# A change to a kernel

A Trainium2 kernel in raw Bass. Each change is traced through the code before it is run; then its result is given, and at the end why.

## The kernel

This version passes the check below. Parts that the changes do not touch are left out, as marked.

~~~python
from contextlib import ExitStack
import math
import numpy as np
import concourse.bass as bass
from concourse import mybir
F32 = mybir.dt.float32
F32R = mybir.dt.float32r
U8 = mybir.dt.uint8
U32 = mybir.dt.uint32
I32 = mybir.dt.int32
ALU = mybir.AluOpType
ACT = mybir.ActivationFunctionType
AX = mybir.AxisListType
P = 128
HEADS = 16
EPS = 1e-5
CLIP = 50.0
TOP = 2
def xattn_moe(nc, x, ctx, mask, W_q, W_k, W_v, W_o, gate_w, w1, w2, out):
    B, SQ, D = x.shape
    SK = ctx.shape[1]
    E, _, F = w1.shape
    DH = D // HEADS
    TILES = -(-SK // P)
    FULL = SK // P
    TAIL = SK - FULL * P
    GROUPS = 4
    HG = HEADS // GROUPS
    GQ = HG * SQ
# ... lines 30 to 42 stand in the diff
    KEYS = [cols.stop - cols.start for cols in KEY_COLS]
    SCALE = 1.0 / math.sqrt(DH)
# ... lines 45 to 48 left out
    QB = 4
    NQ = QB * SQ
    QSTEPS = B // QB
    DVE_NORMS = 4
    FC = F // P
    CAP = B * SQ
    ROW = D + 2
    TOKEN, HOME, WEIGHT = 0, D, D + 1
    NB = 8
    YCHUNKS = 8
    YB = B // YCHUNKS
    YPOOL = YB // 4
# ... lines 61 to 90 stand in the diff
        engine.sem_inc(told, 1)
    es = ExitStack()
    with es:
        def sb(name, shape, dt=F32):
            return es.enter_context(nc.sbuf_tensor(name, shape, dt))
        def ps(name, shape):
            return es.enter_context(nc.psum_tensor(name, shape, F32))
        def sem(name):
            return es.enter_context(nc.semaphore(name))
        ident = sb("ident", [P, P])
# ... lines 101 to 105 left out
        mask_rows = sb("mask_rows", [B, SQ])
        mask_f = sb("mask_f", [SQ, B])
        w_turned = sb("w_turned", [P, 4, P])
# ... lines 109 to 112 left out
        xT = xT_and_ctx[:, 0:B * SQ]
# ... lines 114 to 116 left out
        ctxT = sb("ctxT", [P, TILES * P])
        k_full = sb("k_full", [P, KSTEPS, KC * P])
        q_full = sb("q_full", [P, SQ])
        k_hi = sb("k_hi", [P, TILES * P], F32R)
        k_lo = sb("k_lo", [P, TILES * P], F32R)
# ... lines 122 to 131 stand in the diff
        attnT = sb("attnT", [P, SQ])
# ... lines 133 to 135 left out
        rows = sb("rows", [SQ, TOP, ROW])
        zT = sb("zT", [P, SQ])
        gate_sb = sb("gate_sb", [P, E])
        logits = sb("logits", [SQ, E])
# ... lines 140 to 149 left out
        chosen = sb("chosen", [SQ, E])
        place = sb("place", [SQ, E])
# ... lines 152 to 155 left out
        base = sb("base", [SQ, E])
        before = sb("before", [SQ, SQ])
        ones = sb("ones", [SQ, SQ])
# ... lines 159 to 179 left out
        tile_in = [values[:, n * ROW:(n + 1) * ROW] for n in range(NB)]
        tile_out = [ctx_nat[1][:, n, :] for n in range(NB)]
        tile_home = [sb(f"tile_home{n}", [P, 1], U32) for n in range(NB)]
# ... lines 183 to 195 stand in the diff
        ctx_turned = sem("ctx_turned")
        ctxT_ready = sem("ctxT_ready")
        keys_projected = sem("keys_projected")
        mask_cast = sem("mask_cast")
        mask_in_psum = sem("mask_in_psum")
        mask_ready = sem("mask_ready")
        cleared = sem("cleared")
        ident_ready = sem("ident_ready")
        o_cleared = sem("o_cleared")
# ... lines 205 to 212 left out
        xT_in_psum = sem("xT_in_psum")
        xT_ready = sem("xT_ready")
        q_spread = sem("q_spread")
        q_stack_cleared = sem("q_stack_cleared")
        q_hi_ready = sem("q_hi_ready")
# ... lines 218 to 224 stand in the diff
        k_stacked = [sem(f"k_stacked{k}") for k in range(KSTEPS)]
        scores_ready = sem("scores_ready")
        exp_ready = sem("exp_ready")
        probs_ready = sem("probs_ready")
        pv_done = sem("pv_done")
# ... lines 230 to 236 left out
        gate_loaded = sem("gate_loaded")
# ... lines 238 to 247 left out
        place_ready = sem("place_ready")
# ... lines 249 to 265 left out
        tileT_ready = sem("tileT_ready")
# ... lines 267 to 280 left out
        dve_passed = sem("dve_passed")
# ... lines 282 to 287 stand in the diff
                engine.wait_ge(y_loaded[c], 16 * TOP)
                arithmetic.tensor_tensor(x_all[:, cols, :], x_all[:, cols, :], y_all[0][:, cols, :], ALU.add
                                         ).then_inc(first_added, 1)
                engine.wait_ge(first_added, c + 1)
# ... lines 292 to 295 left out
        def _(sp):
            def load_ctx(b, p):
                sp.dma_start(ctx_nat[p][:, 0:FULL, :],
                             ctx[b, 0:FULL * P, :].rearrange("(p t) d -> p t d", t=FULL)
                             ).then_inc(ctx_loaded[p], 16)
                sp.dma_start(ctx_nat[p][0:TAIL, FULL, :], ctx[b, FULL * P:SK, :]
                             ).then_inc(ctx_loaded[p], 16)
            for n, w in enumerate((W_q, W_k, W_v, W_o)):
                sp.dma_start(w_nat[:, n, :], w).then_inc(w_loaded, 16)
# ... lines 305 to 310 left out
            sp.dma_start(gate_sb[:], gate_w).then_inc(gate_loaded, 16)
# ... lines 312 to 316 left out
            def stack_keys(p, b):
                for k in range(KSTEPS):
                    sp.wait_ge(k_split, KSTEPS * b + k + 1)
# ... lines 320 to 397 left out
        def _(pool):
# ... lines 399 to 457 left out
            def route(f):
# ... lines 459 to 461 left out
                for k in range(TOP):
                    nc.gpsimd.indirect_dma_start(
                        out=expert_rows[0:E * CAP, :], out_offset=bass.IndirectOffsetOnAxis(ap=row_atu[:, k:k + 1], axis=0),
                        in_=rows[:, k, :], in_offset=None).then_inc(rows_sent, 16)
# ... lines 466 to 492 left out
        def _(pe):
            def turn_ctx(into, p, k):
                for j in range(KC):
                    n = P if k * KC + j < FULL else TAIL
                    last = nc.tensor.transpose(into[:, j * P:j * P + n], ctx_nat[p][0:n, k * KC + j, :],
                                               ident[0:n, 0:n])
                return last
# ... lines 500 to 510 stand in the diff
                                            w_turned[:, WV, :], start=True, stop=True)
                return last
            def turn_tokens(into, r):
                pe.wait_ge(normed_ready, QB * (r + 1))
                for j in range(QB):
# ... lines 516 to 565 stand in the diff
                last.then_inc(scores_ready, 1)
# ... lines 567 to 600 stand in the diff
            pe.wait_ge(q_stacked, QD)
            pe.wait_ge(k_stacked[0], KD)
            score_chunk(0, 0)
            def attend(i, p, b, last_one):
                for c in range(CHUNKS):
                    if c + 1 < CHUNKS:
# ... lines 607 to 613 stand in the diff
                        pe.wait_ge(q_stacked, QD * (b + 2))
# ... lines 615 to 628 stand in the diff
                                pe.wait_ge(o_cleared, 1)
# ... lines 630 to 636 stand in the diff
            with pe.Fori(1, B // 2 - 1) as i:
                attend(i, 0, 2 * i, False)
                attend(i, 1, 2 * i + 1, False)
            attend(B // 2 - 1, 0, B - 2, False)
# ... lines 641 to 658 stand in the diff
                pe.wait_ge(w1_ready, t + 1)
# ... lines 660 to 666 stand in the diff
            def down(t, n):
                expert = pe.value_load(table[0:1, 0, bass.ds(t, 1)], min_val=0, max_val=E - 1)
                pe.wait_ge(hidden_ready, t + 1)
# ... lines 670 to 676 stand in the diff
            turn_tile(0, 0, 0)
            def tile(t, n, i):
                if not (isinstance(t, int) and t == NT - 1):
# ... lines 680 to 690 left out
        @block.scalar
# ... lines 692 to 726 stand in the diff
            for step, (name, k) in enumerate(ALONE):
# ... lines 728 to 749 stand in the diff
            attend(1)
            with act.Fori(1, B // 2 - 1) as i:
                attend(2 * i)
                attend(2 * i + 1)
# ... lines 754 to 772 stand in the diff
                if not (isinstance(t, int) and t == NT - 1):
# ... lines 774 to 780 left out
            tile(NT - 1, 0)
# ... lines 782 to 820 stand in the diff
                    dve.wait_ge(x_loaded[r], 16)
                for b in range(r * QB, (r + 1) * QB):
                    ins = nc.vector.bn_stats(stats[:, b, :], x_all[:, b, :])
                ins.then_inc(stats_ready, 1)
# ... lines 825 to 827 left out
                ins.then_inc(moments_ready, 1)
            def first_norm(r):
                dve.wait_ge(rstd_ready, r + 1)
                for j in range(QB):
                    b = r * QB + j
                    nc.vector.tensor_scalar(normed[r][:, j, :], x_all[:, b, :], moments[:, b, 0:1],
                                            rstd[:, b:b + 1], ALU.subtract, ALU.mult).then_inc(normed_ready, 1)
            dve.wait_ge(mask_loaded, 16)
            nc.vector.tensor_copy(mask_rows[:], mask_u8[:]).then_inc(mask_cast, 1)
# ... lines 837 to 842 left out
            for r in range(2, QSTEPS):
# ... lines 844 to 854 stand in the diff
            nc.vector.tensor_copy(first_row[:], base_i[0:1, :]).then_inc(ids_step, 1)
            nc.vector.tensor_copy(home[:], home_i[:]).then_inc(homes_next, 1)
            nc.vector.tensor_copy(tile_no[:], tile_i[:]).then_inc(ids_step, 1)
# ... lines 858 to 871 stand in the diff
                for h in range(2):
                    dst = attn[:].rearrange("q (g s h d) -> q s h g d", g=GROUPS, s=2, h=2)[:, :, h, :, :]
                    r = rden[:].rearrange("q (s h) g -> q s h g", s=2)[:, :, h, :]
# ... lines 875 to 891 stand in the diff
                carry_wait(dve, dve_passed)
                nc.vector.bn_aggr(moments1[:], stats1[:]).then_inc(moments1_ready, 1)
            def norm_tokens(f):
# ... lines 895 to 897 left out
                for k in range(TOP):
# ... lines 899 to 908 stand in the diff
                carry_wait(dve, dve_passed)
                nc.vector.max_index(top_at[:], top8[:], logits[:]).then_inc(top_at_ready, 1)
                nc.vector.tensor_tensor(gate_diff[:], top8[:, 1:2], top8[:, 0:1], ALU.subtract
                                        ).then_inc(gate_diff_ready, 1)
            def pick(f):
# ... lines 914 to 916 left out
                nc.vector.tensor_tensor(picks[:], expert_ids[:].unsqueeze(1).broadcast_to([SQ, TOP, E]),
                                        top_atf[:].unsqueeze(2).broadcast_to([SQ, TOP, E]), ALU.is_equal
# ... lines 919 to 933 stand in the diff
                dve.wait_ge(weight_ready, f + 1)
                nc.vector.tensor_tensor(rows[:, 1, WEIGHT:WEIGHT + 1], rows[:, 0, WEIGHT:WEIGHT + 1], gate_exp[:],
                                        ALU.mult).then_inc(weights_ready, 1)
                dve.wait_ge(place_of_ready, f + 1)
# ... lines 938 to 952 stand in the diff
                        take_sums(b - 1)
                    if c >= 1:
# ... lines 955 to 968 stand in the diff
# ... lines 969 to 974 left out
# ... lines 975 to 981 stand in the diff
                    pick(B - 1)
            step = 0
            def chain(ins):
                nonlocal step
# ... lines 986 to 992 stand in the diff
            chain(nc.vector.tensor_copy(tiles_of[:], tiles_s[:]))
            nc.vector.tensor_scalar(unused[:], tiles_of[:], -1.0, float(CAP // P), ALU.mult, ALU.add
# ... lines 995 to 1021 left out
            def take_home(t, n, i):
                dve.wait_ge(tile_loaded[n], 16 * (i + 1))
                if not isinstance(t, int) or t >= NB:
                    dve.wait_ge(y_sent[n], 16 * i)
# ... lines 1026 to 1032 stand in the diff
                if not (isinstance(t, int) and t == NT - 1):
# ... lines 1034 to 1068 left out
~~~

## The check

Each version is built for the chip and then run in the instruction-level simulator with its race detector on. The run must end, and the outputs must be finite and agree with the reference within bounds. A version can fail by a data race, a semaphore race, a deadlock, NaN or inf, wrong values, a read of memory that it has not written, or a refusal by the build. The simulator fills memory that was never written with NaN and refuses most reads of bytes that still belong to an earlier tile. The race detector takes semaphore waits and drains, with what follows from them, as order. Queue order serves between TensorE's matmuls and transposes, except in the row-tile case below; on another engine it does not order a compute instruction's write after an earlier compute instruction's read, whatever the distance. It also counts as data races, when nothing orders them, two engines on one PSUM bank and 32-partition quadrant, reads included; two matmuls from different row tiles of one tiling mode into one bank and quadrant; and two Pool instructions in which different Q7 cores both read or both write the same 16 partitions, the cores being counted from each operand's start partition. A wait on an engine's compute instruction covers its earlier compute instructions. Most reads of SBUF or PSUM bytes last written under another tensor's name are refused, padding included.

## Change 1, to the kernel above

~~~diff
--- before.py
+++ after.py
@@ -30,13 +30,14 @@
     PAIRS = HEADS // 2
     VW = 2 * DH + 1
     PQ = 2 * SQ
-    CB = 3
-    CHUNKS = TILES * GROUPS // CB
-    RING = 8
-    LAST_CHUNK = [(t * GROUPS + GROUPS - 1) // CB for t in range(TILES)]
+    UNITS = [3, 2, 3, 2, 3, 2, 3, 2, 2, 2] * 2
+    CHUNKS = len(UNITS)
+    FIRST_UNIT = [sum(UNITS[:c]) for c in range(CHUNKS)]
+    RING = CHUNKS // 2
+    RING_UNITS = FIRST_UNIT[RING]
+    SB0, SB1 = 3, 2
     HALVES = 2 * TILES
-    LAG = 2
-    HALF_AT = [4 * (h // 6) + LAG + (2, 2, 2, 4, 4, 4)[h % 6] for h in range(HALVES)]
+    HALF_AT = [5, 5, 6, 6, 8, 8] + [10] * 6 + [12, 15, 15, 15, 18, 18, 20, 20] + [22] * 4
     KC = 4
     KSTEPS = TILES // KC
     KEY_COLS = [slice(k * KC * P, min((k + 1) * KC * P, SK)) for k in range(KSTEPS)]
@@ -61,30 +62,44 @@
     NOWHERE = 1 << 20
     NT = (TOP * B * SQ + E * (P - 1)) // P
     assert (NT - 1) % NB == 0 and CAP % P == 0
-    assert CHUNKS == 16 and TILES == 12 and B % 2 == 0 and D == P
+    assert sum(UNITS) == TILES * GROUPS and 2 * RING_UNITS == TILES * GROUPS
+    assert max(UNITS[0::2]) <= SB0 and max(UNITS[1::2]) <= SB1
+    assert TILES == 12 and B % 2 == 0 and D == P
     PREPARE = [("query", 0)]
     for k in range(KSTEPS):
         PREPARE += [("turn", k), ("key", k)]
     PREPARE += [("value", k) for k in range(KSTEPS)]
     FINISH = [("heads", 0), ("queries", 0), ("project", 0), ("tokens", 0), ("gate", 0), ("rank", 0)]
-    STEPS = (PREPARE[1:7] + FINISH[:3] + PREPARE[:1] + PREPARE[7:8] + FINISH[3:5] + PREPARE[8:] + FINISH[5:])
+    STEPS = [("turn", 0), ("turn", 1), ("key", 0), ("key", 1), ("heads", 0), ("query", 0), ("queries", 0),
+             ("turn", 2), ("project", 0), ("key", 2), ("value", 0), ("tokens", 0), ("gate", 0), ("value", 1),
+             ("value", 2), ("rank", 0)]
+    STEP_AT = [0, 1, 2, 4, 4, 5, 8, 8, 9, 10, 12, 12, 13, 14, 17, 19]
     IN_LAST = [s in FINISH for s in STEPS]
     ALONE = PREPARE[7:9] + [("first query", n) for n in range(2)] + PREPARE[9:]
     FIRST_STEPS = [s if s in PREPARE else ("norm", QSTEPS - len(FINISH) + FINISH.index(s)) for s in STEPS]
-    assert len(STEPS) == CHUNKS and QSTEPS - len(FINISH) == 2
-    PROJECTED, GATED = STEPS.index(("project", 0)), STEPS.index(("gate", 0))
-    def scratch_step(b, c):
-        if isinstance(b, int) and b == B - 1:
-            c = sum(IN_LAST[:c])
-        return len(STEPS) * b + len(ALONE) + c
+    assert len(STEPS) == len(STEP_AT) and len(STEPS) % 2 == 0 and QSTEPS - len(FINISH) == 2
+    PROJECTED, GATED = [STEP_AT[STEPS.index((name, 0))] for name in ("project", "gate")]
+    def scratch_step(b, n):
+        return len(STEPS) * b + len(ALONE) + n
+    def scratch_use(b, n):
+        use = len(ALONE) + n
+        return use % 2, len(STEPS) // 2 * b + use // 2
     def planned(b, c):
-        if isinstance(b, int) and b == 0:
-            return FIRST_STEPS[c]
-        if isinstance(b, int) and b == B - 1 and not IN_LAST[c]:
-            return None, 0
-        return STEPS[c]
-    def last_tile(c):
-        return (c * CB + CB - 1) // GROUPS
+        first = isinstance(b, int) and b == 0
+        last = isinstance(b, int) and b == B - 1
+        steps = [n for n in range(len(STEPS)) if STEP_AT[n] == c and (not last or IN_LAST[n])]
+        return [((FIRST_STEPS if first else STEPS)[n], sum(IN_LAST[:n]) if last else n) for n in steps]
+    NEEDS = {("queries", 0): ("heads", 0), ("project", 0): ("queries", 0), ("gate", 0): ("tokens", 0)}
+    NEEDS.update({("key", k): ("turn", k) for k in range(KSTEPS)})
+    def needed_use(step, b):
+        if step not in NEEDS:
+            return None
+        n = STEPS.index(NEEDS[step])
+        return scratch_use(b, sum(IN_LAST[:n]) if isinstance(b, int) and b == B - 1 else n)
+    def chunk_of(unit):
+        return max(c for c in range(CHUNKS) if FIRST_UNIT[c] <= unit)
+    def last_tile_under(c):
+        return (FIRST_UNIT[c] + UNITS[c] - 1 - RING_UNITS) // GROUPS
     def later(b, least=1):
         return not isinstance(b, int) or b >= least
     def carry_wait(engine, told):
@@ -122,10 +137,10 @@
         k_stack = [sb(f"k_stack{p}", [P, GROUPS, TILES * P], F32R) for p in range(2)]
         v_both = sb("v_both", [P, 2, TILES, PAIRS, VW])
         v_ones = [v_both[:, p, :, :, :] for p in range(2)]
-        probs = sb("probs", [P, RING, CB, GQ])
-        first_normed = probs[0:SQ, 0, :, :].rearrange("q m c -> q (m c)")[:, 0:2 * QB * D].rearrange(
+        probs = sb("probs", [P, RING_UNITS, GQ])
+        first_normed = probs[0:SQ, 0:3, :].rearrange("q m c -> q (m c)")[:, 0:2 * QB * D].rearrange(
             "q (n j d) -> q n j d", n=2, j=QB)
-        w_nat = probs[:, 1, :, :].rearrange("p m c -> p (m c)")[:, 0:4 * P].rearrange("p (n c) -> p n c", n=4)
+        w_nat = probs[:, 3:5, :].rearrange("p m c -> p (m c)")[:, 0:4 * P].rearrange("p (n c) -> p n c", n=4)
         o_raw = sb("o_raw", [P, GQ])
         rden = sb("rden", [SQ, 4, GROUPS])
         attn = sb("attn", [SQ, D])
@@ -183,13 +198,16 @@
         w1_tile = ctxT[:, 0:2 * F].rearrange("p (n f) -> p n f", n=2)
         tileT = ctxT[:, 2 * F:2 * F + 2 * P].rearrange("p (n r) -> p n r", n=2)
         hiddenT = k_full[:, 0:2, :].rearrange("p n (c r) -> p n c r", c=FC)
-        y_all = [probs[0:SQ].rearrange("p r m q -> p (r m q)")[:, 0:B * D].rearrange("q (b d) -> q b d", b=B),
+        y_all = [probs[0:SQ].rearrange("p u q -> p (u q)")[:, 0:B * D].rearrange("q (b d) -> q b d", b=B),
                  xT_and_ctx[0:SQ, 0:E * F].rearrange("q (b d) -> q b d", b=B)]
         expert_rows = nc.dram_tensor("expert_rows", [E * CAP + P, ROW], F32, kind="Internal").ap()
         outputs = nc.dram_tensor("expert_outputs", [TOP * B * SQ, D], F32, kind="Internal").ap()
-        scores = ps("scores", [P, 2, CB, 512])
+        scores = ps("scores", [P, SB0 + SB1, 512])
         o_sum = ps("o_sum", [P, 512])
-        scratch = ps("scratch", [P, 512])
+        scratch = ps("scratch", [P, 2, 512])
+        hidden_in = [scores[:, n, :] for n in range(2)]
+        y_in = [scores[:, 2 + n, 0:D] for n in range(2)]
+        turned_in = [scores[:, 4, 0:P], scratch[:, 0, 0:P]]
         x_loaded = [sem(f"x_loaded{h}") for h in range(2)]
         w_loaded = sem("w_loaded")
         mask_loaded = sem("mask_loaded")
@@ -218,7 +236,7 @@
         q_stacked = sem("q_stacked")
         ctx_loaded = [sem(f"ctx_loaded{p}") for p in range(2)]
         scratch_filled = sem("scratch_filled")
-        scratch_emptied = sem("scratch_emptied")
+        scratch_emptied = [sem(f"scratch_emptied{n}") for n in range(2)]
         k_hi_ready = sem("k_hi_ready")
         k_split = sem("k_split")
         q_split = sem("q_split")
@@ -282,6 +300,17 @@
         pool_passed = sem("pool_passed")
         sp_passed = sem("sp_passed")
         WQ, WK, WV, WO = range(4)
+        FIRST_KEYS_IN = (3, 4, 2)
+        def score_banks(c):
+            first = SB0 * (c % 2)
+            return scores[:, first:first + UNITS[c], 0:GQ]
+        def probs_of(c):
+            first = FIRST_UNIT[c] % RING_UNITS
+            return probs[:, first:first + UNITS[c], :]
+        def all_emptied(engine, b, n):
+            for late in range(2):
+                bank, use = scratch_use(b, n - 1 - late)
+                engine.wait_ge(scratch_emptied[bank], use + 1)
         def add_outputs(engine, arithmetic, start, stop, first_added, both_added):
             for c in range(YCHUNKS):
                 cols = slice(c * YB + start, c * YB + stop)
@@ -500,11 +529,11 @@
             def project_k(into, k):
                 return nc.tensor.matmul(into[:, 0:KEYS[k]], w_turned[:, WK, :], ctxT[:, KEY_COLS[k]],
                                         start=True, stop=True)
-            def project_q(b):
+            def project_q(scratch, b):
                 cols = slice(b * SQ, (b + 1) * SQ) if isinstance(b, int) else bass.ds(b * SQ, SQ)
                 last = nc.tensor.matmul(scratch[:, 0:SQ], w_turned[:, WQ, :], xT[:, cols], start=True, stop=True)
                 return last
-            def project_v(k):
+            def project_v(scratch, k):
                 for j in range(KC):
                     t = k * KC + j
                     last = nc.tensor.matmul(scratch[:, j * P:(j + 1) * P], ctxT[:, t * P:(t + 1) * P],
@@ -516,50 +545,54 @@
                     last = nc.tensor.transpose(into[:, j * SQ:(j + 1) * SQ], normed[r][:, j, :],
                                                ident[0:SQ, 0:SQ])
                 return last
-            def into_scratch(name, k, p, b, f, step):
-                if not (isinstance(step, int) and step == 0):
-                    pe.wait_ge(scratch_emptied, step)
+            def into_scratch(name, k, p, b, f, at, needs=None):
+                if needs:
+                    pe.wait_ge(scratch_emptied[needs[0]], needs[1] + 1)
+                bank, use = at
+                if not (isinstance(use, int) and use == 0):
+                    pe.wait_ge(scratch_emptied[bank], use)
+                into = scratch[:, bank, :]
                 if name == "norm":
-                    last = turn_tokens(scratch, k)
+                    last = turn_tokens(into, k)
                 elif name == "first query":
-                    last = project_q(k)
+                    last = project_q(into, k)
                 elif name == "query":
-                    last = project_q(B - 1 if isinstance(b, int) and b + 1 == B else b + 1)
+                    last = project_q(into, B - 1 if isinstance(b, int) and b + 1 == B else b + 1)
                 elif name == "turn":
-                    last = turn_ctx(scratch, p, k)
+                    last = turn_ctx(into, p, k)
                 elif name == "key":
-                    last = project_k(scratch, k)
+                    last = project_k(into, k)
                 elif name == "value":
-                    last = project_v(k)
+                    last = project_v(into, k)
                 elif name == "heads":
                     pe.wait_ge(o_taken, f + 1)
                     for n in range(4):
-                        last = nc.tensor.transpose(scratch[0:SQ, n * P:(n + 1) * P],
+                        last = nc.tensor.transpose(into[0:SQ, n * P:(n + 1) * P],
                                                    o_raw[:, n * SQ:(n + 1) * SQ], ident[:])
                 elif name == "queries":
-                    last = nc.tensor.transpose(scratch[:, 0:SQ], attn[:], ident[0:SQ, 0:SQ])
+                    last = nc.tensor.transpose(into[:, 0:SQ], attn[:], ident[0:SQ, 0:SQ])
                 elif name == "project":
-                    last = nc.tensor.matmul(scratch[0:SQ, 0:D], attnT[:], w_turned[:, WO, :],
+                    last = nc.tensor.matmul(into[0:SQ, 0:D], attnT[:], w_turned[:, WO, :],
                                             start=True, stop=True)
                 elif name == "tokens":
                     pe.wait_ge(rows_ready, f + 1)
-                    last = nc.tensor.transpose(scratch[:, 0:SQ], rows[:, 0, TOKEN:D], ident[0:SQ, 0:SQ])
+                    last = nc.tensor.transpose(into[:, 0:SQ], rows[:, 0, TOKEN:D], ident[0:SQ, 0:SQ])
                 elif name == "gate":
                     if isinstance(f, int) and f == 0:
                         pe.wait_ge(gate_loaded, 16)
-                    last = nc.tensor.matmul(scratch[0:SQ, 0:E], zT[:], gate_sb[:], start=True, stop=True)
+                    last = nc.tensor.matmul(into[0:SQ, 0:E], zT[:], gate_sb[:], start=True, stop=True)
                 else:
                     pe.wait_ge(chosen_ready, f + 1)
                     if isinstance(f, int) and f == 0:
                         pe.wait_ge(before_step, 2)
                         pe.wait_ge(rows_ones_ready, 1)
-                    nc.tensor.matmul(scratch[0:SQ, 0:E], before[:], chosen[:], start=True, stop=True)
-                    last = nc.tensor.matmul(scratch[0:SQ, E:2 * E], ones[:], chosen[:], start=True, stop=True)
+                    nc.tensor.matmul(into[0:SQ, 0:E], before[:], chosen[:], start=True, stop=True)
+                    last = nc.tensor.matmul(into[0:SQ, E:2 * E], ones[:], chosen[:], start=True, stop=True)
                 last.then_inc(scratch_filled, 1)
             def score_chunk(p, c):
-                for m in range(CB):
-                    t, g = divmod(c * CB + m, GROUPS)
-                    last = nc.tensor.matmul(scores[:, c % 2, m, 0:GQ],
+                for m in range(UNITS[c]):
+                    t, g = divmod(FIRST_UNIT[c] + m, GROUPS)
+                    last = nc.tensor.matmul(score_banks(c)[:, m, :],
                                             k_stack[p][:, g, t * P:(t + 1) * P],
                                             q_stack[p][:, :, g, :],
                                             start=True, stop=True)
@@ -567,34 +600,35 @@
             def weigh_values(p, h):
                 t, s = divmod(h, 2)
                 for g in range(GROUPS):
-                    c, m = divmod(t * GROUPS + g, CB)
+                    u = (t * GROUPS + g) % RING_UNITS
                     last = nc.tensor.matmul(o_sum[32 * g:32 * g + VW, s * PQ:(s + 1) * PQ],
                                             v_ones[p][:, t, 2 * g + s, :],
-                                            probs[:, c % RING, m, s * PQ:(s + 1) * PQ],
+                                            probs[:, u, s * PQ:(s + 1) * PQ],
                                             start=(t == 0 and s == 0), stop=(t == TILES - 1),
                                             skip_group_check=True)
                 last.then_inc(pv_done, 1)
             pe.wait_ge(w_loaded, 64)
             pe.wait_ge(ident_ready, 2)
             for n in range(4):
-                last = nc.tensor.transpose(scores[:, 1, 2, n * P:(n + 1) * P], w_nat[:, n, :], ident[:])
+                last = nc.tensor.transpose(scores[:, 3, n * P:(n + 1) * P], w_nat[:, n, :], ident[:])
             last.then_inc(w_in_psum, 1)
             pe.wait_ge(ctx_loaded[0], 32)
             pe.wait_ge(cleared, 3)
             for k in range(KSTEPS):
-                turn_ctx(scores[:, 0, k, :], 0, k).then_inc(ctx_turned, 1)
+                turn_ctx(scores[:, k, :], 0, k).then_inc(ctx_turned, 1)
             pe.wait_ge(w_turned_ready, 1)
             for k in range(KSTEPS):
                 pe.wait_ge(ctxT_ready, k + 1)
-                project_k(scores[:, 1, k, :], k).then_inc(keys_projected, 1)
+                project_k(scores[:, FIRST_KEYS_IN[k], :], k).then_inc(keys_projected, 1)
             pe.wait_ge(mask_cast, 1)
-            nc.tensor.transpose(scores[0:SQ, 0, 2, 0:B], mask_rows[:], ident[0:B, 0:B]).then_inc(mask_in_psum, 1)
+            pe.wait_ge(o_cleared, 1)
+            nc.tensor.transpose(o_sum[0:SQ, 448:448 + B], mask_rows[:], ident[0:B, 0:B]).then_inc(mask_in_psum, 1)
             for step, (name, k) in enumerate(ALONE):
                 if (name, k) == ("first query", 0):
                     for r in range(2):
-                        turn_tokens(scores[:, 0, r, :], r).then_inc(xT_in_psum, 1)
+                        turn_tokens(scores[:, r, :], r).then_inc(xT_in_psum, 1)
                     pe.wait_ge(xT_ready, 1)
-                into_scratch(name, k, 0, 0, None, step)
+                into_scratch(name, k, 0, 0, None, (step % 2, step // 2))
             pe.wait_ge(xT_ready, 2)
             pe.wait_ge(k_split, KSTEPS)
             pe.wait_ge(mask_ready, 1)
@@ -607,7 +641,7 @@
                         if later(b) or c >= 1:
                             pe.wait_ge(exp_ready, CHUNKS * b + c)
                         for k in range(1, KSTEPS):
-                            if c + 1 == k * KC * GROUPS // CB:
+                            if c + 1 == chunk_of(k * KC * GROUPS):
                                 pe.wait_ge(k_stacked[k], KD * (b + 1))
                         score_chunk(p, c + 1)
                     elif not last_one:
@@ -615,14 +649,13 @@
                         pe.wait_ge(k_stacked[0], KD * (b + 2))
                         pe.wait_ge(exp_ready, CHUNKS * b + c)
                         score_chunk(1 - p, 0)
-                    name, k = planned(b, c)
-                    if name == "turn" and k == 0:
-                        pe.wait_ge(ctx_loaded[1 - p], 32 * (i + 1 + p))
-                    if name:
-                        into_scratch(name, k, 1 - p, b + 1, b - 1, scratch_step(b, c))
+                    for (name, k), n in planned(b, c):
+                        if name == "turn" and k == 0:
+                            pe.wait_ge(ctx_loaded[1 - p], 32 * (i + 1 + p))
+                        into_scratch(name, k, 1 - p, b + 1, b - 1, scratch_use(b, n), needed_use((name, k), b))
                     for h in range(HALVES):
                         if HALF_AT[h] == c:
-                            pe.wait_ge(probs_ready, CHUNKS * b + LAST_CHUNK[h // 2] + 1)
+                            pe.wait_ge(probs_ready, CHUNKS * b + chunk_of(h // 2 * GROUPS + GROUPS - 1) + 1)
                             if h == 0 and later(b):
                                 pe.wait_ge(o_taken, b)
                             elif h == 0:
@@ -630,7 +663,7 @@
                                 pe.wait_ge(cleared, 9)
                             weigh_values(p, h)
                         elif HALF_AT[h] == c + CHUNKS and later(b):
-                            pe.wait_ge(probs_ready, CHUNKS * (b - 1) + LAST_CHUNK[h // 2] + 1)
+                            pe.wait_ge(probs_ready, CHUNKS * (b - 1) + chunk_of(h // 2 * GROUPS + GROUPS - 1) + 1)
                             weigh_values(1 - p, h)
             attend(0, 0, 0, False)
             attend(0, 1, 1, False)
@@ -641,18 +674,19 @@
             attend(B // 2 - 1, 1, B - 1, True)
             for h in range(HALVES):
                 if HALF_AT[h] >= CHUNKS:
-                    pe.wait_ge(probs_ready, CHUNKS * (B - 1) + LAST_CHUNK[h // 2] + 1)
+                    pe.wait_ge(probs_ready, CHUNKS * (B - 1) + chunk_of(h // 2 * GROUPS + GROUPS - 1) + 1)
                     weigh_values(1, h)
             for n, (name, k) in enumerate(FINISH):
-                into_scratch(name, k, None, None, B - 1, scratch_step(B - 1, CHUNKS) + n)
-            pe.wait_ge(scratch_emptied, scratch_step(B - 1, CHUNKS) + len(FINISH))
+                into_scratch(name, k, None, None, B - 1, scratch_use(B - 1, len(FINISH) + n),
+                             scratch_use(B - 1, len(FINISH) + FINISH.index(NEEDS[name, k])) if (name, k) in NEEDS else None)
+            all_emptied(pe, B - 1, 2 * len(FINISH))
             pe.wait_ge(table_ready, 2)
             pe.wait_ge(w_experts_loaded, 16 * (1 + E))
             def turn_tile(t, n, i):
                 pe.wait_ge(tile_loaded[n], 16 * (i + 1))
                 if not isinstance(t, int) or t >= 2:
                     pe.wait_ge(tileT_ready, t - 1)
-                nc.tensor.transpose(scores[:, n % 2, 2, 0:P], tile_in[n][:, TOKEN:D], ident[:]
+                nc.tensor.transpose(turned_in[n % 2], tile_in[n][:, TOKEN:D], ident[:]
                                     ).then_inc(tile_turned, 1)
             def up(t, n):
                 pe.wait_ge(tileT_ready, t + 1)
@@ -660,7 +694,7 @@
                 if not isinstance(t, int) or t >= 2:
                     pe.wait_ge(hidden_ready, t - 1)
                 for c in range(FC):
-                    last = nc.tensor.matmul(scores[:, n % 2, 0, c * P:(c + 1) * P],
+                    last = nc.tensor.matmul(hidden_in[n % 2][:, c * P:(c + 1) * P],
                                             w1_tile[:, n % 2, c * P:(c + 1) * P], tileT[:, n % 2, :],
                                             start=True, stop=True)
                 last.then_inc(hidden_in_psum, 1)
@@ -670,7 +704,7 @@
                 if not isinstance(t, int) or t >= 2:
                     pe.wait_ge(y_ready, t - 1)
                 for c in range(FC):
-                    last = nc.tensor.matmul(scores[:, n % 2, 1, 0:D], hiddenT[:, n % 2, c, :],
+                    last = nc.tensor.matmul(y_in[n % 2], hiddenT[:, n % 2, c, :],
                                             w2_sb[:, bass.ds(expert, 1), c, :].rearrange("f o d -> f (o d)"),
                                             start=(c == 0), stop=(c == FC - 1))
                 last.then_inc(y_in_psum, 1)
@@ -692,35 +726,35 @@
         def _(act):
             act.wait_ge(w_in_psum, 1)
             nc.scalar.copy(w_turned[:, WQ:WV, :].rearrange("p n (h d g) -> p n h d g", h=HG, d=DH),
-                           scores[:, 1, 2, WQ * P:WV * P].rearrange("p (n g h d) -> p n h d g", n=2, g=GROUPS, h=HG))
-            nc.scalar.copy(w_turned[:, WV:, :].rearrange("p n d -> p (n d)"), scores[:, 1, 2, WV * P:]
+                           scores[:, 3, WQ * P:WV * P].rearrange("p (n g h d) -> p n h d g", n=2, g=GROUPS, h=HG))
+            nc.scalar.copy(w_turned[:, WV:, :].rearrange("p n d -> p (n d)"), scores[:, 3, WV * P:]
                            ).then_inc(w_turned_ready, 1)
             for k in range(KSTEPS):
                 act.wait_ge(ctx_turned, k + 1)
-                nc.scalar.copy(ctxT[:, KEY_COLS[k]], scores[:, 0, k, 0:KEYS[k]]).then_inc(ctxT_ready, 1)
-            def take(name, k, b, f, step):
+                nc.scalar.copy(ctxT[:, KEY_COLS[k]], scores[:, k, 0:KEYS[k]]).then_inc(ctxT_ready, 1)
+            def take(name, k, b, f, step, bank):
                 if name not in ("norm", "turn", "key", "first query", "query", "queries", "tokens"):
                     return
                 act.wait_ge(scratch_filled, step + 1)
                 if name == "norm":
-                    nc.scalar.copy(xT[:, k * NQ:(k + 1) * NQ], scratch[:, 0:NQ]).then_inc(scratch_emptied, 1)
+                    nc.scalar.copy(xT[:, k * NQ:(k + 1) * NQ], scratch[:, bank, 0:NQ]).then_inc(scratch_emptied[bank], 1)
                 elif name == "turn":
-                    nc.scalar.copy(ctxT[:, KEY_COLS[k]], scratch[:, 0:KEYS[k]]).then_inc(scratch_emptied, 1)
+                    nc.scalar.copy(ctxT[:, KEY_COLS[k]], scratch[:, bank, 0:KEYS[k]]).then_inc(scratch_emptied[bank], 1)
                 elif name == "key":
                     if later(b):
                         act.wait_ge(k_split, KSTEPS * (b - 1) + k + 1)
-                    nc.scalar.copy(k_full[:, k, 0:KEYS[k]], scratch[:, 0:KEYS[k]]).then_inc(scratch_emptied, 1)
+                    nc.scalar.copy(k_full[:, k, 0:KEYS[k]], scratch[:, bank, 0:KEYS[k]]).then_inc(scratch_emptied[bank], 1)
                 elif name == "first query":
                     if k:
                         act.wait_ge(q_split, k)
-                    nc.scalar.copy(q_full[:], scratch[:, 0:SQ]).then_inc(scratch_emptied, 1)
+                    nc.scalar.copy(q_full[:], scratch[:, bank, 0:SQ]).then_inc(scratch_emptied[bank], 1)
                 elif name == "query":
                     act.wait_ge(q_split, b + 1)
-                    nc.scalar.copy(q_full[:], scratch[:, 0:SQ]).then_inc(scratch_emptied, 1)
+                    nc.scalar.copy(q_full[:], scratch[:, bank, 0:SQ]).then_inc(scratch_emptied[bank], 1)
                 elif name == "queries":
-                    nc.scalar.copy(attnT[:], scratch[:, 0:SQ]).then_inc(scratch_emptied, 1)
+                    nc.scalar.copy(attnT[:], scratch[:, bank, 0:SQ]).then_inc(scratch_emptied[bank], 1)
                 else:
-                    nc.scalar.copy(zT[:], scratch[:, 0:SQ]).then_inc(scratch_emptied, 1)
+                    nc.scalar.copy(zT[:], scratch[:, bank, 0:SQ]).then_inc(scratch_emptied[bank], 1)
             def second_share(f):
                 act.wait_ge(gate_diff_ready, f + 1)
                 nc.scalar.activation(gate_exp[:], gate_diff[:], ACT.Exp).then_inc(gate_exp_ready, 1)
@@ -728,22 +762,21 @@
                 if (name, k) == ("first query", 0):
                     for r in range(2):
                         act.wait_ge(xT_in_psum, r + 1)
-                        nc.scalar.copy(xT[:, r * NQ:(r + 1) * NQ], scores[:, 0, r, 0:NQ]).then_inc(xT_ready, 1)
+                        nc.scalar.copy(xT[:, r * NQ:(r + 1) * NQ], scores[:, r, 0:NQ]).then_inc(xT_ready, 1)
                 if name == "value":
                     act.wait_ge(scratch_filled, step + 1)
                     nc.scalar.copy(v_ones[0][:, k * KC:(k + 1) * KC, :, 0:2 * DH],
-                                   scratch[:].rearrange("p (t n d) -> p t n d", t=KC, n=PAIRS)
-                                   ).then_inc(scratch_emptied, 1)
-                take(name, k, 0, None, step)
+                                   scratch[:, step % 2, :].rearrange("p (t n d) -> p t n d", t=KC, n=PAIRS)
+                                   ).then_inc(scratch_emptied[step % 2], 1)
+                take(name, k, 0, None, step, step % 2)
             def attend(b):
                 for c in range(CHUNKS):
                     act.wait_ge(scores_ready, CHUNKS * b + c + 1)
                     if later(b) or c >= RING:
-                        act.wait_ge(pv_done, HALVES * b + 2 * last_tile(c - RING) + 2)
-                    nc.scalar.activation(probs[:, c % RING, :, :], scores[:, c % 2, :, 0:GQ], ACT.Exp,
-                                         scale=SCALE).then_inc(exp_ready, 1)
-                    name, k = planned(b, c)
-                    take(name, k, b + 1, b - 1, scratch_step(b, c))
+                        act.wait_ge(pv_done, HALVES * b + 2 * last_tile_under(c) + 2)
+                    nc.scalar.activation(probs_of(c), score_banks(c), ACT.Exp, scale=SCALE).then_inc(exp_ready, 1)
+                    for (name, k), n in planned(b, c):
+                        take(name, k, b + 1, b - 1, scratch_step(b, n), scratch_use(b, n)[0])
                     if c == GATED + 2 and later(b):
                         second_share(b - 1)
             attend(0)
@@ -754,19 +787,19 @@
             attend(B - 2)
             attend(B - 1)
             for n, (name, k) in enumerate(FINISH):
-                take(name, k, None, B - 1, scratch_step(B - 1, CHUNKS) + n)
+                take(name, k, None, B - 1, scratch_step(B - 1, len(FINISH) + n), scratch_use(B - 1, len(FINISH) + n)[0])
             second_share(B - 1)
             nc.scalar.activation(warm[:], gate_diff[:], ACT.Gelu_apprx_tanh)
             def take_tile(t, n):
                 act.wait_ge(tile_turned, t + 1)
                 if not isinstance(t, int) or t >= 2:
                     act.wait_ge(hidden_in_psum, t - 1)
-                nc.scalar.copy(tileT[:, n % 2, :], scores[:, n % 2, 2, 0:P]).then_inc(tileT_ready, 1)
+                nc.scalar.copy(tileT[:, n % 2, :], turned_in[n % 2]).then_inc(tileT_ready, 1)
             def gelu(t, n):
                 act.wait_ge(hidden_in_psum, t + 1)
                 if not isinstance(t, int) or t >= 2:
                     act.wait_ge(y_in_psum, t - 1)
-                nc.scalar.activation(hiddenT[:, n % 2, :, :], scores[:, n % 2, 0, :].rearrange("p (c r) -> p c r", c=FC),
+                nc.scalar.activation(hiddenT[:, n % 2, :, :], hidden_in[n % 2].rearrange("p (c r) -> p c r", c=FC),
                                      ACT.Gelu_apprx_tanh).then_inc(hidden_ready, 1)
             take_tile(0, 0)
             def tile(t, n):
@@ -782,39 +815,41 @@
         @block.vector
         def _(dve):
             nc.vector.memset(o_sum[:], 0.0).then_inc(o_cleared, 1)
-            def split_keys(b, k, step):
+            def split_keys(b, k, at):
                 cols = KEY_COLS[k]
-                dve.wait_ge(scratch_emptied, step + 1)
+                bank, use = at
+                dve.wait_ge(scratch_emptied[bank], use + 1)
                 if later(b):
                     dve.wait_ge(k_stacked[k], KD * b)
                 nc.vector.tensor_copy(k_hi[:, cols], k_full[:, k, 0:KEYS[k]]).then_inc(k_hi_ready, 1)
                 dve.wait_ge(k_hi_ready, KSTEPS * b + k + 1)
                 nc.vector.tensor_tensor(k_lo[:, cols], k_full[:, k, 0:KEYS[k]], k_hi[:, cols].bitcast(F32),
                                         ALU.subtract).then_inc(k_split, 1)
-            def split_queries(b, step):
-                dve.wait_ge(scratch_emptied, step + 1)
+            def split_queries(b, at):
+                bank, use = at
+                dve.wait_ge(scratch_emptied[bank], use + 1)
                 if later(b):
                     dve.wait_ge(q_spread, QS * b)
                 nc.vector.tensor_copy(q_parts[:, 0, :], q_full[:]).then_inc(q_hi_ready, 1)
                 dve.wait_ge(q_hi_ready, b + 1)
                 nc.vector.tensor_tensor(q_parts[:, 1, :], q_full[:], q_parts[:, 0, :].bitcast(F32), ALU.subtract
                                         ).then_inc(q_split, 1)
-            def split(name, k, b, step):
+            def split(name, k, b, at):
                 if name == "key":
-                    split_keys(b, k, step)
+                    split_keys(b, k, at)
                 if name == "query":
-                    split_queries(b + 1, step)
-            def take_values(p, k, step):
+                    split_queries(b + 1, at)
+            def take_values(p, k, step, bank):
                 dve.wait_ge(scratch_filled, step + 1)
                 nc.vector.tensor_copy(v_ones[p][:, k * KC:(k + 1) * KC, :, 0:2 * DH],
-                                      scratch[:].rearrange("p (t n d) -> p t n d", t=KC, n=PAIRS)
-                                      ).then_inc(scratch_emptied, 1)
+                                      scratch[:, bank, :].rearrange("p (t n d) -> p t n d", t=KC, n=PAIRS)
+                                      ).then_inc(scratch_emptied[bank], 1)
             def first_keys(k):
                 cols = KEY_COLS[k]
                 dve.wait_ge(keys_projected, k + 1)
-                nc.vector.tensor_copy(k_hi[:, cols], scores[:, 1, k, 0:KEYS[k]]).then_inc(k_hi_ready, 1)
+                nc.vector.tensor_copy(k_hi[:, cols], scores[:, FIRST_KEYS_IN[k], 0:KEYS[k]]).then_inc(k_hi_ready, 1)
                 dve.wait_ge(k_hi_ready, k + 1)
-                nc.vector.tensor_tensor(k_lo[:, cols], scores[:, 1, k, 0:KEYS[k]], k_hi[:, cols].bitcast(F32),
+                nc.vector.tensor_tensor(k_lo[:, cols], scores[:, FIRST_KEYS_IN[k], 0:KEYS[k]], k_hi[:, cols].bitcast(F32),
                                         ALU.subtract).then_inc(k_split, 1)
             def moments_of(r):
                 if r < 2:
@@ -844,11 +879,11 @@
                 moments_of(r)
                 if r == 3:
                     for n in range(2):
-                        split_queries(n, ALONE.index(("first query", n)))
+                        split_queries(n, divmod(ALONE.index(("first query", n)), 2)[::-1])
             for r in range(2, DVE_NORMS):
                 first_norm(r)
             dve.wait_ge(mask_in_psum, 1)
-            nc.vector.tensor_copy(mask_f[:], scores[0:SQ, 0, 2, 0:B]).then_inc(mask_ready, 1)
+            nc.vector.tensor_copy(mask_f[:], o_sum[0:SQ, 448:448 + B]).then_inc(mask_ready, 1)
             dve.wait_ge(ids_step, 4)
             nc.vector.tensor_copy(expert_ids[:], expert_ids_i[:]).then_inc(ids_step, 1)
             nc.vector.tensor_copy(base[:], base_i[:]).then_inc(ids_step, 1)
@@ -858,14 +893,15 @@
             dve.wait_ge(ids_step, 8)
             def clip(b, c):
                 dve.wait_ge(exp_ready, CHUNKS * b + c + 1)
-                chunk = probs[:, c % RING, :, :].rearrange("p m q -> p (m q)")
+                chunk = probs_of(c).rearrange("p u q -> p (u q)")
                 nc.vector.tensor_scalar(chunk, chunk, LOW, HIGH, ALU.max, ALU.min).then_inc(probs_ready, 1)
             def take_sums(b):
                 dve.wait_ge(pv_done, HALVES * (b + 1))
                 nc.vector.tensor_copy(o_raw[:], o_sum[:, 0:GQ]).then_inc(o_taken, 1)
-            def heads(f, step):
+            def heads(f, step, at):
+                bank, use = at
                 dve.wait_ge(scratch_filled, step + 1)
-                sums = scratch[0:SQ, :].rearrange("q (s h g w) -> q s h g w", s=2, h=2, g=GROUPS)
+                sums = scratch[0:SQ, bank, :].rearrange("q (s h g w) -> q s h g w", s=2, h=2, g=GROUPS)
                 nc.vector.reciprocal(rden[:].rearrange("q (s h) g -> q s h g", s=2),
                                      sums[:, :, :, :, 2 * DH]).then_inc(rden_ready, 1)
                 dve.wait_ge(rden_ready, f + 1)
@@ -875,17 +911,18 @@
                     ins = nc.vector.tensor_tensor(
                         dst, sums[:, :, h, :, h * DH:(h + 1) * DH],
                         r.unsqueeze(3).broadcast_to([SQ, 2, GROUPS, DH]), ALU.mult)
-                ins.then_inc(scratch_emptied, 1)
+                ins.then_inc(scratch_emptied[bank], 1)
             def tokens_of(f):
                 return x_all[:, bass.ds(f, 1), :].rearrange("q o d -> q (o d)")
-            def project(f, step):
+            def project(f, step, at):
+                bank, use = at
                 dve.wait_ge(scratch_filled, step + 1)
                 if isinstance(f, int) and f == 0:
                     dve.wait_ge(mask_ready, 1)
-                nc.vector.scalar_tensor_tensor(out=tokens_of(f), in0=scratch[0:SQ, 0:D],
+                nc.vector.scalar_tensor_tensor(out=tokens_of(f), in0=scratch[0:SQ, bank, 0:D],
                                                scalar=mask_f[:, bass.ds(f, 1)], in1=tokens_of(f),
-                                               op0=ALU.mult, op1=ALU.add).then_inc(scratch_emptied, 1)
-                dve.wait_ge(scratch_emptied, step + 1)
+                                               op0=ALU.mult, op1=ALU.add).then_inc(scratch_emptied[bank], 1)
+                dve.wait_ge(scratch_emptied[bank], use + 1)
                 carry_wait(dve, dve_passed)
                 nc.vector.bn_stats(stats1[:], tokens_of(f)).then_inc(stats1_ready, 1)
                 dve.wait_ge(stats1_ready, f + 1)
@@ -899,10 +936,11 @@
                     ins = nc.vector.tensor_scalar(rows[:, k, TOKEN:D], tokens_of(f), moments1[:, 0:1],
                                                   rstd1[:, 1:2], ALU.subtract, ALU.mult)
                 ins.then_inc(rows_ready, 1)
-            def best_two(f, step):
+            def best_two(f, step, at):
+                bank, use = at
                 dve.wait_ge(scratch_filled, step + 1)
-                nc.vector.tensor_copy(logits[:], scratch[0:SQ, 0:E]).then_inc(scratch_emptied, 1)
-                dve.wait_ge(scratch_emptied, step + 1)
+                nc.vector.tensor_copy(logits[:], scratch[0:SQ, bank, 0:E]).then_inc(scratch_emptied[bank], 1)
+                dve.wait_ge(scratch_emptied[bank], use + 1)
                 carry_wait(dve, dve_passed)
                 nc.vector.max(top8[:], logits[:]).then_inc(top_ready, 1)
                 dve.wait_ge(top_ready, f + 1)
@@ -919,15 +957,16 @@
                                         ).then_inc(picks_ready, 1)
                 dve.wait_ge(picks_ready, f + 1)
                 nc.vector.tensor_tensor(chosen[:], picks[:, 0, :], picks[:, 1, :], ALU.add).then_inc(chosen_ready, 1)
-            def rank(f, step):
+            def rank(f, step, at):
+                bank, use = at
                 dve.wait_ge(gate_exp_ready, f + 1)
                 nc.vector.tensor_scalar(gate_sum[:], gate_exp[:], 1.0, None, ALU.add).then_inc(gate_sum_ready, 1)
                 dve.wait_ge(scratch_filled, step + 1)
-                nc.vector.tensor_tensor(place[:], scratch[0:SQ, 0:E], base[:], ALU.add).then_inc(place_ready, 1)
+                nc.vector.tensor_tensor(place[:], scratch[0:SQ, bank, 0:E], base[:], ALU.add).then_inc(place_ready, 1)
                 dve.wait_ge(gate_sum_ready, f + 1)
                 nc.vector.reciprocal(rows[:, 0, WEIGHT:WEIGHT + 1], gate_sum[:]).then_inc(weight_ready, 1)
-                nc.vector.tensor_tensor(base[:], scratch[0:SQ, E:2 * E], base[:], ALU.add
-                                        ).then_inc(scratch_emptied, 1)
+                nc.vector.tensor_tensor(base[:], scratch[0:SQ, bank, E:2 * E], base[:], ALU.add
+                                        ).then_inc(scratch_emptied[bank], 1)
                 dve.wait_ge(place_ready, f + 1)
                 nc.vector.tensor_tensor(place_of[:], picks[:], place[:].unsqueeze(1).broadcast_to([SQ, TOP, E]),
                                         ALU.mult).then_inc(place_of_ready, 1)
@@ -938,15 +977,15 @@
                 nc.vector.tensor_reduce(row_at[:], place_of[:], AX.X, ALU.add).then_inc(row_at_ready, 1)
                 dve.wait_ge(row_at_ready, f + 1)
                 nc.vector.tensor_copy(row_atu[:], row_at[:]).then_inc(routes_ready, 1)
-            def finish(name, f, step):
+            def finish(name, f, step, at):
                 if name == "heads":
-                    heads(f, step)
+                    heads(f, step, at)
                 if name == "project":
-                    project(f, step)
+                    project(f, step, at)
                 if name == "gate":
-                    best_two(f, step)
+                    best_two(f, step, at)
                 if name == "rank":
-                    rank(f, step)
+                    rank(f, step, at)
             def attend(p, b):
                 for c in range(CHUNKS):
                     if c == HALF_AT[-1] + 1 - CHUNKS and later(b):
@@ -955,14 +994,13 @@
                         clip(b, c - 1)
                     elif later(b):
                         clip(b - 1, CHUNKS - 1)
-                    name, k = planned(b, c)
                     if later(b) and c == PROJECTED + 2:
                         norm_tokens(b - 1)
-                    if name == "value":
-                        take_values(1 - p, k, scratch_step(b, c))
-                    if c:
-                        split(*planned(b, c - 1), b + 1, scratch_step(b, c - 1))
-                    finish(name, b - 1, scratch_step(b, c))
+                    for (name, k), n in planned(b, c):
+                        if name == "value":
+                            take_values(1 - p, k, scratch_step(b, n), scratch_use(b, n)[0])
+                        split(name, k, b + 1, scratch_use(b, n))
+                        finish(name, b - 1, scratch_step(b, n), scratch_use(b, n))
                     if later(b) and c == GATED + 1:
                         pick(b - 1)
             attend(0, 0)
@@ -975,7 +1013,7 @@
             clip(B - 1, CHUNKS - 1)
             take_sums(B - 1)
             for n, (name, k) in enumerate(FINISH):
-                finish(name, B - 1, scratch_step(B - 1, CHUNKS) + n)
+                finish(name, B - 1, scratch_step(B - 1, len(FINISH) + n), scratch_use(B - 1, len(FINISH) + n))
                 if name == "project":
                     norm_tokens(B - 1)
                 if name == "gate":
@@ -986,7 +1024,7 @@
                 step += 1
                 ins.then_inc(table_step, 1)
                 dve.wait_ge(table_step, step)
-            dve.wait_ge(scratch_emptied, scratch_step(B - 1, CHUNKS) + len(FINISH))
+            all_emptied(dve, B - 1, 2 * len(FINISH))
             chain(nc.vector.scalar_tensor_tensor(out=tiles_i[:], in0=base[0:1, :], scalar=float(P - 1),
                                                  in1=first_row[:], op0=ALU.add, op1=ALU.subtract))
             chain(nc.vector.tensor_scalar(tiles_s[:], tiles_i[:], int(math.log2(P)), None, ALU.arith_shift_right))
@@ -1026,7 +1064,7 @@
                 nc.vector.tensor_copy(tile_home[n][:], tile_in[n][:, HOME:HOME + 1]).then_inc(home_ready, 1)
             def weigh(t, n):
                 dve.wait_ge(y_in_psum, t + 1)
-                nc.vector.tensor_scalar(tile_out[n], scores[:, n % 2, 1, 0:D], tile_in[n][:, WEIGHT:WEIGHT + 1],
+                nc.vector.tensor_scalar(tile_out[n], y_in[n % 2], tile_in[n][:, WEIGHT:WEIGHT + 1],
                                         None, ALU.mult).then_inc(y_ready, 1)
             place_w1(0, 0)
             def tile(t, n, i):
~~~

### Trace

1. Inventory, in diff order.
- Constants: CB gives way to UNITS, with CHUNKS 16→20, RING 8→10, RING_UNITS=24, and new HALF_AT.
- Step plan: STEPS gets STEP_AT, scratch_use gives (bank, use), planned returns a list, and NEEDS is new.
- probs becomes [P,24,GQ]; the first_normed, w_nat and y_all views move with it.
- PSUM: scores goes from 6 banks to 5, scratch from 1 to 2, o_sum stays 1. scratch_emptied becomes one semaphore per bank.
- PE: into_scratch, score_chunk, weigh_values, the prologue banks, the mask transpose into o_sum, the attend loop, the tail and the MoE banks.
- ACT: copies take a bank, exp waits on last_tile_under, and the tail and MoE views change.
- DVE: every scratch reader takes (bank, use), and the splits move from step c-1 to c.

2. Constants. One UNITS half is 3+2+3+2+3+2+3+2+2+2=24, so the sum is 48=12·4. FIRST_UNIT = 0,3,5,8,10,13,15,18,20,22, then the same plus 24. No chunk crosses the ring end (chunk 9 is units 22-23). Even chunks have at most 3 units, odd chunks 2. HALF_AT has 6+6+8+4=24 entries. PSUM is 5+1+2=8 banks, as 6+1+1 was. probs had 8·3 units and has 24, so SBUF does not grow.

3. Are score banks reused too soon? Even chunks use banks 0-2, odd ones 3-4. `score_chunk(p, c + 1)` follows `exp_ready >= CHUNKS*b + c`, so chunk c-1 of the same parity has been read. At c=19, chunk 0 of the next batch waits for 20b+19, hence chunk 18. This closes.

4. Prologue. Weights go into bank 3 and ctx into 0,1,2. Keys go into 3,4,2: bank 3 after `w_turned_ready`, bank 4 unused, bank 2 after `ctxT_ready >= 3`. Tokens use banks 0,1 after the same ctxT waits. Before score chunk 0, PE waits for `xT_ready` 2 and `k_split` KSTEPS, which cover the readers of all five banks.

5. The mask goes to `o_sum[0:SQ, 448:448 + B]`. DVE's memset is ordered by `pe.wait_ge(o_cleared, 1)`, and DVE's read by `pe.wait_ge(mask_ready, 1)` before attend. The transpose sets written-bits there. By the Trainium skill's PSUM page, a start matmul clears the whole bank in its quadrant, and h=0 has start in all four quadrants. Columns to 480 fit in 512. The PV sums use 0:GQ; the exact SQ is not printed. Even an overlap would leave the used rows right, because the first PV of each column overwrites. Unused rows in an overlap would reach o_raw but not the head sums read.

6. ACT against the probs ring. Chunk 10 covers units 24-26 over 0-2: last_tile_under=0, wait 24b+2. Chunk 14: units 10-12, tile 3, wait 24b+8. Chunk 0: (2-24)//4=-6, wait 24b-10, so 14 halves of the previous batch, through tile 6, the tile held there. Chunk 1 gives -5, wait 24b-8, through tile 7, which owns unit 28. Chunk 4 asks for tile 9, chunk 6 for tile 10, chunk 8 for tile 11. No overwrite precedes its reader.

7. Does that wait on something PE does later? Chunk 10 needs halves from PE iteration 5; 13 needs 8; 14 to 19 need 10. Next batch's chunks 0-2 need 15, chunk 3 needs 18, chunk 4 needs its iteration 0, chunks 6-8 its iteration 2. All are earlier than the iterations blocked by those exps.

8. Are halves issued after their probs? The chunks completing tiles 0..11 are 1,2,4,6,7,9,11,12,14,16,17,19. Halves run at 5,6,8,10,10,10,12/15,15,18,20,22,22, and DVE clips chunk c-1 at iteration c. Tile 11 at next iteration 2 needs clip 19, done at DVE iteration 0. take_sums is at c=3, after PE's iteration 2. Heads at c=4 and h=0 at c=5 need o_taken, set there. No cycle.

9. Scratch numbering. ALONE has 5 entries, so step n is global use 16b+5+n, bank (5+n)%2, index 8b+(5+n)//2. First: turn 0 of batch 0 is bank 1 use 2, after ALONE uses 1 and 3. Middle: turn 0 of batch b waits emptied[1] >= 8b+2, which is value 2 of b-1; turn 1 waits emptied[0] >= 8b+3, which is rank. Last: compressed n 0..5, then FINISH 6..11; all_emptied takes 11 and 10, one per bank. One bank's next fill waits for its previous emptying, so ACT and DVE increments on one semaphore cannot cross.

10. The single count used to order each step after the other bank's copy. What lost its order?
- key k needs ctxT of turn k; queries needs attn; project needs attnT; gate needs zT. All four are in NEEDS, and PE waits needs[1]+1.
- tokens waits rows_ready, rank waits chosen_ready, heads waits o_taken.
- value k reads ctxT after key k's wait on the turn.
- query reads xT of batch b+2: xT_ready 2 covers the first eight, and norms of batch 0 are covered by later bank waits.
- PV of the next batch reads v_ones after turn 0 has waited value 2. In batch 31, heads at c=4 waits emptied[1] >= 250, the same covering.

11. WAR on single buffers. ctxT, attnT, zT, o_raw and attn are rewritten after a wait on scratch_filled of a later PE instruction. k_full waits k_split, q_full waits q_split. v_ones waits scratch_filled, behind PV of b-1, which ended at iteration 2.

12. Step timing. DVE's key split at c=2 waits for ACT's copy at c=2, which needs PE iteration 2 only. tokens at 12 follows norm_tokens at 11; gate 13, pick 14, second_share 15, rank 19. value 2 at 17 needs gate emptied at 13. The query split is now at c=5, before key 2 at c=10, where the old order had it after all keys. Could the queue that spreads q_parts want key 2 first? The lines between 320 and 397 are left out, so this stays open and carries no finding.

13. Key waits: chunk_of(16)=6 and chunk_of(32)=13, the first chunks touching those tiles, so k_stacked is met in time.

14. MoE. hidden uses banks 0,1, y banks 2,3, turns bank 4 and scratch 0. The final probs_ready wait covers exp of chunk 19, and all_emptied covers scratch. Reuse two tiles later waits hidden_ready, y_ready or tileT_ready t-1. The double buffers have separate banks, so no two engines share one unordered.

15. Operands: project and rank each have one PSUM tensor input, and slices keep their shapes; [P,U,GQ] matches on both sides of exp. `probs[0:SQ,0:3]` and `probs[:,3:5]` are overwritten by exp chunks 0 and 1 only after PE read them, ordered by scores_ready.

16. Weighing. No fault follows from the printed lines. The riskiest access is PE reading a buffer emptied from the other bank, closed by `pe.wait_ge(scratch_emptied[needs[0]], needs[1] + 1)`. The remaining doubt is the unseen DMA queue's order against the earlier query split, which would show as a deadlock. The forecast is a pass.

Verdict before the run: it passes the check (chance of passing: 77 in 100).

### Result

The version passed the check. It also gave the right result on a Trainium2 chip.

## Why change 1 passed

A near version failed with a data race:

~~~text
RaceCondition: Single-core race (core 0)
READ(zT) without proper synchronization with prior op WRITE(zT) which is Activation instruction #67, but this READ is only synchronized with Activation instructions through #66.
Prior Instruction I-3858 : ACT TensorCopy wait:S[scratch_filled]>=33 out=[dt.float32@zT_set:[[100, 128], [1, 100]]] in=[dt.float32@scratch_set:[[1024, 128], [1, 100]]]  update:S[scratch_emptied0]++1
[cut]
~~~

From that version to this one:

~~~diff
--- before.py
+++ after.py
@@ -90,4 +90,11 @@
         steps = [n for n in range(len(STEPS)) if STEP_AT[n] == c and (not last or IN_LAST[n])]
         return [((FIRST_STEPS if first else STEPS)[n], sum(IN_LAST[:n]) if last else n) for n in steps]
+    NEEDS = {("queries", 0): ("heads", 0), ("project", 0): ("queries", 0), ("gate", 0): ("tokens", 0)}
+    NEEDS.update({("key", k): ("turn", k) for k in range(KSTEPS)})
+    def needed_use(step, b):
+        if step not in NEEDS:
+            return None
+        n = STEPS.index(NEEDS[step])
+        return scratch_use(b, sum(IN_LAST[:n]) if isinstance(b, int) and b == B - 1 else n)
     def chunk_of(unit):
         return max(c for c in range(CHUNKS) if FIRST_UNIT[c] <= unit)
@@ -539,5 +546,7 @@
                                                ident[0:SQ, 0:SQ])
                 return last
-            def into_scratch(name, k, p, b, f, at):
+            def into_scratch(name, k, p, b, f, at, needs=None):
+                if needs:
+                    pe.wait_ge(scratch_emptied[needs[0]], needs[1] + 1)
                 bank, use = at
                 if not (isinstance(use, int) and use == 0):
@@ -644,5 +653,5 @@
                         if name == "turn" and k == 0:
                             pe.wait_ge(ctx_loaded[1 - p], 32 * (i + 1 + p))
-                        into_scratch(name, k, 1 - p, b + 1, b - 1, scratch_use(b, n))
+                        into_scratch(name, k, 1 - p, b + 1, b - 1, scratch_use(b, n), needed_use((name, k), b))
                     for h in range(HALVES):
                         if HALF_AT[h] == c:
@@ -669,5 +678,6 @@
                     weigh_values(1, h)
             for n, (name, k) in enumerate(FINISH):
-                into_scratch(name, k, None, None, B - 1, scratch_use(B - 1, len(FINISH) + n))
+                into_scratch(name, k, None, None, B - 1, scratch_use(B - 1, len(FINISH) + n),
+                             scratch_use(B - 1, len(FINISH) + FINISH.index(NEEDS[name, k])) if (name, k) in NEEDS else None)
             all_emptied(pe, B - 1, 2 * len(FINISH))
             pe.wait_ge(table_ready, 2)
~~~

The easiest place to break is the gate matmul, which reads `zT[:]` after ACT's tokens copy. With two scratch banks, tokens (n=11) lands in bank 0 and gate (n=12) in bank 1. In batch 1 the bank wait of gate is `scratch_emptied[1]` >= 16, which value 0 meets and which says nothing of zT. The line that keeps it right is `pe.wait_ge(scratch_emptied[needs[0]], needs[1] + 1)`, here bank 0 >= 17.

The near version lacks that line. Its message shows the ACT copy into zT with `scratch_filled>=33`, which is step 16+5+11=32, tokens of batch 1, incrementing `scratch_emptied0`. The reader is likely the gate matmul, the one printed reader of zT.

In the full batches every other pair in NEEDS already shares a bank, so gate alone needs the new wait there. In the last batch and the tail, where the FINISH steps alternate banks, queries and project need it too (that failure not run).

The deciding rule is the message's: a read must be synchronized with the prior write of its bytes. The code gives the order only through the semaphore of the bank that the producing copy empties.

The trace in hindsight. The forecast was right. Step 10 decided it: it listed the reads that lost the single count and named "gate needs zT", and step 16 quoted the closing line. Step 11 holds, but loosely for o_raw: `take_sums` itself waits `pv_done` >= 24(b+1), whose PE work follows the transposes in heads, and DVE's waits on scratch_filled from `heads` on stand earlier in its own order. Step 1 overstates one thing: `take_values` reads scratch but takes `step, bank`, not (bank, use). The other counts recompute as written. Step 12 left a doubt resting on left-out lines, the DMA order against the earlier query split; the pass settles it for the simulator, and the right result on the chip agrees. Step 5 noted SQ as not printed; the message's zT shape shows 100, so GQ is 400 and the mask columns from 448 do not overlap the sums.

To carry over. When one completion counter is split into one per buffer, list each consumer of copied-out data that the single counter ordered, compute the bank of producer and consumer in full and compressed schedules, and check for an explicit wait wherever the banks differ.
